# A change to a kernel

A Trainium2 kernel in Tile. Each change is traced through the code before it is run; then its result is given, and at the end why.

## The inputs

The reference program's inputs, by name, type and shape:

~~~text
x: float32 [4, 96, 56, 56]
L0_conv_w_qkv: float32 [144, 96]
L0_conv_w_proj: float32 [96, 48]
L0_conv_b_proj: float32 [96]
L1_conv_w_in: float32 [384, 96]
L1_conv_conv_w: float32 [192, 1, 3, 3]
L1_conv_conv_b: float32 [192]
L1_conv_x_proj_weight: float32 [8, 38, 192]
L1_conv_dt_projs_weight: float32 [8, 192, 6]
L1_conv_dt_projs_bias: float32 [8, 192]
L1_conv_A_logs: float32 [1536, 16]
L1_conv_Ds: float32 [1536]
L1_conv_ln_w: float32 [192]
L1_conv_ln_b: float32 [192]
L1_conv_w_out: float32 [96, 192]
L2_conv_w1: float32 [192, 96]
L2_conv_b1: float32 [192]
L2_conv_w2: float32 [96, 192]
L2_conv_b2: float32 [96]
L2_conv_ln_w: float32 [96]
L2_conv_ln_b: float32 [96]
L3_conv_in_proj_w: float32 [384, 96]
L3_conv_conv_w: float32 [192, 1, 3, 3]
L3_conv_conv_b: float32 [192]
L3_conv_x_proj_w: float32 [4, 38, 192]
L3_conv_dt_proj_w: float32 [4, 192, 6]
L3_conv_dt_proj_b: float32 [4, 192]
L3_conv_A_log: float32 [4, 192, 16]
L3_conv_Ds: float32 [4, 192]
L3_conv_ln_g: float32 [192]
L3_conv_ln_b: float32 [192]
L3_conv_c1_w: float32 [384, 192, 1, 1]
L3_conv_c1_b: float32 [384]
L3_conv_bn1_g: float32 [384]
L3_conv_bn1_b: float32 [384]
L3_conv_bn1_m: float32 [384]
L3_conv_bn1_v: float32 [384]
L3_conv_c2_w: float32 [384, 1, 3, 3]
L3_conv_c2_b: float32 [384]
L3_conv_bn2_g: float32 [384]
L3_conv_bn2_b: float32 [384]
L3_conv_bn2_m: float32 [384]
L3_conv_bn2_v: float32 [384]
L3_conv_c3_w: float32 [96, 384, 1, 1]
L3_conv_c3_b: float32 [96]
L3_conv_se1_w: float32 [48, 96]
L3_conv_se1_b: float32 [48]
L3_conv_se2_w: float32 [96, 48]
L3_conv_se2_b: float32 [96]
~~~

## The kernel

This version passes the check below. Parts that the changes do not touch are left out, as marked.

~~~python
from contextlib import ExitStack, contextmanager
import numpy as np
import concourse.bass as bass
import concourse.tile as tile
from concourse import mybir
from concourse.masks import make_identity
F32 = mybir.dt.float32
AF = mybir.ActivationFunctionType
ALU = mybir.AluOpType
AX = mybir.AxisListType
PSUM = bass.MemoryType.PSUM
DRAM = bass.MemoryType.DRAM
B, C, H, W = 4, 96, 56, 56
L = H * W
CH = 448
NCH = L // CH
HEADS, HD = 3, 16
DI, NS, R = 192, 16, 6
NB = DI // 64
NPAIR = B // 2
FF = 2 * DI
WIN = 7
KT = 112
NKT = L // KT
# ... lines 25 to 27 left out
def flat(t):
    return t.rearrange("p a b -> p (a b)")
# ... lines 30 to 32 left out
def spread(ap, n):
    p, c = ap.shape
    return ap.unsqueeze(1).to_broadcast([p, n, c])
@contextmanager
def in_order(tc):
    traced = tc.nc.cur_bb.bb.instructions
    first = traced[-1]
    yield
    start = next(k for k in reversed(range(len(traced))) if traced[k] is first) + 1
    last = {}
    for i in traced[start:]:
        if i.engine in last:
            tc.add_manual_dep(
                i, last[i.engine].name,
                mybir.DependencyInfo(mybir.DependencyClass.NoSync, mybir.DependencyReason.DATA),
                reason="in_order",
            )
        last[i.engine] = i
class Net:
    def __init__(self, ctx, tc, d):
        self.tc, self.nc, self.d = tc, tc.nc, d
        nc = self.nc
        cp = ctx.enter_context(tc.tile_pool(name="const", bufs=1))
        self.ident = cp.tile([128, 128], F32, name="ident")
# ... lines 57 to 59 left out
        self.eps = cp.tile([128, 1], F32, name="eps")
# ... lines 61 to 66 left out
    def group_norm(self, x, xn, sp, ps, tag):
        nc = self.nc
        st = sp.tile([C, NCH, 6], F32, name="gn_st")
        for c in range(NCH):
            nc.vector.bn_stats(st[:, c, :], x[:, c * CH : (c + 1) * CH])
        mv = sp.tile([C, 2], F32, name="gn_mv")
# ... lines 73 to 85 left out
        rs = sp.tile([C, 1], F32, name="gn_rs")
        nc.vector.reciprocal(rs, sd)
        nc.vector.tensor_scalar(xn, x, mg, rs, ALU.subtract, ALU.mult)
    def layer0(self, xin, xout):
        nc, tc = self.nc, self.tc
        scale = C ** -0.5
# ... lines 92 to 94 left out
        LEAD = 160
        pairs = (0, 1), (2, 3)
        with ExitStack() as cx:
            wp = cx.enter_context(tc.tile_pool(name="l0w", bufs=1))
            s1 = cx.enter_context(tc.tile_pool(name="l0b", bufs=1))
            ss = cx.enter_context(tc.tile_pool(name="l0s", bufs=2))
            psA = cx.enter_context(tc.tile_pool(name="l0pA", bufs=1, space=PSUM))
# ... lines 102 to 118 left out
            for b in range(B):
                x = s1.tile([128, L], F32, name="x", tag="qa", bufs=2)
                (nc.sync if b % 2 == 0 else nc.scalar).dma_start(x[:C], xin[b])
                xn = s1.tile([128, L], F32, name=f"xn{b}")
# ... lines 123 to 137 left out
            def project(h, c):
                if c == 0:
                    qas.append(s1.tile([128, L], F32, name="qa", bufs=2))
                    kas.append(s1.tile([128, L], F32, name="ka", bufs=2))
                cs = slice(c * CH, (c + 1) * CH)
# ... lines 143 to 195 left out
            def gathered(s):
                h, qc, t = s
                nk = n128[t][1]
                if t == 0:
                    sc["acc"] = psA.tile([128, 512], F32, name="acc")
                for bs in pairs:
                    for i, b in enumerate(bs):
                        nc.tensor.matmul(
                            sc["acc"][rows[b], :CH], va[:nk, t, h, b, :], sc[s, bs][:nk, i],
                            start=t == 0, stop=t == NT - 1,
                        )
            def finish(h, qc):
                cs = slice(qc * CH, (qc + 1) * CH)
                a = ss.tile([128, CH], F32, name="a")
                nc.vector.tensor_copy(a, sc["acc"][:, :CH])
# ... lines 211 to 224 left out
                xs = []
# ... lines 226 to 243 left out
            with in_order(tc):
                sc = {}
                ended = []
# ... lines 247 to 251 left out
                for n, u in enumerate(units[:LEAD]):
                    ps = []
                    for bs in pairs:
                        if places % 3 < 2:
                            p = psE.tile([128, 2, 512], F32, name="s")
                            two = [p[:, 0], p[:, 1]]
                            ps.append((bs[0], p))
                        else:
                            two = [bank() for _ in bs]
# ... lines 261 to 264 left out
                    for b, p in ps:
                        largest(u, b, p)
                    if ended:
                        into_row(*ended.pop())
                    if u[2] == NCH - 1:
                        of_tile(*u[:2])
                        ended.append(u[:2])
# ... lines 272 to 276 left out
                tiles = LEAD // NCH
                done = iter(())
# ... lines 279 to 282 left out
                for at in range(len(steps) + 1):
                    new = steps[at + 1] if at + 1 < len(steps) else None
                    old = steps[at - 1] if at > 0 else None
                    one_pair, other = pairs if at % 2 == 0 else pairs[::-1]
                    if new is not None and new[2] == 0:
                        q1 = (new[1] + 1) * CH
                        assert tiles - len(ended) >= new[0] * NT + -(-q1 // 128)
                    first = [b for b in other if at_u[b] < len(units)]
                    second = [b for b in one_pair[at // 2 % 2 :][:1] if at_u[b] < len(units)]
                    for bs, more in ((one_pair, first), (other, second)):
                        if new is not None:
                            weigh(new, bs)
                        ps = [bank() for _ in more]
                        for b, p in zip(more, ps):
# ... lines 297 to 299 left out
                        for b, p in zip(more, ps):
                            largest(units[at_u[b]], b, p)
                            at_u[b] += 1
                        if old is not None and (bs == one_pair) == bool(first):
                            gathered(old)
                            if old[2] == 0 and old[1] == 0:
                                h = old[0]
                                tag = {"tag": "xn0"} if h == HEADS - 1 else {}
                                aos.append(s1.tile([128, L], F32, name=f"ao{h}", **tag))
                            if old[2] == NT - 1:
                                done = finish(*old[:2])
                                next(done)
                    if ended:
                        into_row(*ended.pop(0))
                    if tiles < len(units) // NCH and min(at_u) >= (tiles + 1) * NCH:
                        t = divmod(tiles, NT)
                        of_tile(*t)
                        ended.append(t)
                        tiles += 1
                    next(done, None)
                    r = at - NCH * NT - 4
                    if r >= 0 and r % 6 == 0 and r < 6 * NCH:
                        project(2, r // 6)
                for _ in done:
                    pass
    def padded(self, pool):
        nc = self.nc
        two = [pool.tile([128, H + 2, W + 2], F32, name=f"xp{i}") for i in range(2)]
        for xp in two:
            nc.gpsimd.memset(xp[:, 0, :], 0.0)
            nc.gpsimd.memset(xp[:, H + 1, :], 0.0)
# ... lines 331 to 352 stand in the diff
                    p = ps.tile([128, 512], F32, name="d")
                    q = p[:, :CH].rearrange("p (h w) -> p h w", w=W)
                    for k in range(on_pe):
                        nc.tensor.matmul(q, old["dg"][:, k, :], tap(k), start=k == 0, stop=k == on_pe - 1)
                if now is not None:
                    now["fill"](c, now["xp"][:, 1 + 8 * c : 9 + 8 * c, 1 : W + 1])
                if old is not None:
# ... lines 360 to 365 stand in the diff
            {o: dram.tile([128, NB, L], F32, name=f"l1u{pr}{o}") for o in orders} for pr in range(NPAIR)
        ]
        xs = [dram.tile([C, L], F32, name=f"l1x{b}") for b in range(B)]
        with ExitStack() as cx:
            wp = cx.enter_context(tc.tile_pool(name="iw", bufs=1))
            sp = cx.enter_context(tc.tile_pool(name="ib", bufs=2))
            s1 = cx.enter_context(tc.tile_pool(name="i1", bufs=1))
            ss = cx.enter_context(tc.tile_pool(name="is", bufs=2))
            ps = cx.enter_context(tc.tile_pool(name="ip", bufs=4, space=PSUM))
            win = self.load(wp, "l1_win")
            cw = self.load(wp, "l1_cw")
            cb = self.load(wp, "l1_cb")
            two = self.padded(s1)
            xn = []
            for b in range(B):
                x = s1.tile([C, L], F32, name=f"xn{b}")
                (nc.sync if b % 2 == 0 else nc.scalar).dma_start(x, xin[b])
                xn.append(x)
            def normalise(b):
                self.group_norm(xn[b], xn[b], ss, ps, "p")
                nc.sync.dma_start(xs[b], xn[b])
            def tile_of(pr, j):
                kept = {}
                def fill(c, dst):
                    p = ps.tile([128, 512], F32, name="p")
                    for half in range(2):
                        nc.tensor.matmul(
                            p[64 * half : 64 * half + 64, :CH], win[:, 64 * j : 64 * j + 64],
                            xn[2 * pr + half][:, c * CH : (c + 1) * CH], start=True, stop=True,
                        )
                    nc.scalar.copy(dst, p[:, :CH].rearrange("p (h w) -> p h w", w=W))
                def cols(parts):
                    cv = kept["cv"]
                    if parts[0] == 0:
                        kept["t"] = sp.tile([128, W, H], F32, name="t", bufs=3)
                    for i in parts:
                        nc.scalar.copy(
                            kept["t"][:, 8 * i : 8 * i + 8, :], view(cv, 8 * i, [[1, 8], [W, H]])
                        )
                    if parts[-1] == NCH - 1:
                        nc.sync.dma_start(us[pr]["cols"][:, j, :], flat(kept["t"]))
                def ended(c, p):
                    if c == 0:
                        kept["cv"] = sp.tile([128, H, W], F32, name="cv")
                    nc.scalar.activation(
                        kept["cv"][:, 8 * c : 8 * c + 8, :], p, AF.Silu, bias=cb[:, j : j + 1]
                    )
                    if last:
                        last[0]((c,))
                    if c < NCH - 1:
                        return
                    cv = kept["cv"]
                    nc.sync.dma_start(us[pr]["rows"][:, j, :], flat(cv))
                    dup = s1.tile([128, H, 2 * W], F32, name="dup")
                    nc.gpsimd.tensor_copy(dup[:, :, 0:W], cv)
                    nc.gpsimd.tensor_copy(dup[:, :, W : 2 * W], cv)
                    for o, at in (("diag", 1), ("anti", -1)):
                        t = sp.tile([128, W, H], F32, name="t", bufs=3)
                        nc.gpsimd.tensor_copy(
                            t, view(dup, 0 if at > 0 else W, [[1, W], [2 * W + at, H]])
# ... lines 426 to 432 stand in the diff
                    normalise(b)
                self.convolve([tile_of(pr, j) for pr in range(NPAIR) for j in range(NB)], two, sp, ps)
                last[0](tuple(range(NCH)))
        return us, xs
    def scans(self, us, dram, ks):
        nc, tc = self.nc, self.tc
        ng = 4
        ngrp = NS // ng
        nk = len(ks)
        NT = 32
        NC = CH // NT
        NC2 = NC // 2
        twice = [o in ("diag", "anti") for o, _ in ks]
        ys = [dram.tile([B, (1 + t) * L, DI], F32, name=f"l1y{k}") for k, t in enumerate(twice)]
        with in_order(tc), ExitStack() as cx:
            wp = cx.enter_context(tc.tile_pool(name="sw", bufs=1))
            st1 = cx.enter_context(tc.tile_pool(name="sst", bufs=2))
            bp = cx.enter_context(tc.tile_pool(name="sbig", bufs=6))
            hp = cx.enter_context(tc.tile_pool(name="sh", bufs=6))
            p2 = cx.enter_context(tc.tile_pool(name="s2", bufs=2))
            pse = cx.enter_context(tc.tile_pool(name="spe", bufs=3, space=PSUM))
            pst = cx.enter_context(tc.tile_pool(name="spt", bufs=2, space=PSUM))
            psy = cx.enter_context(tc.tile_pool(name="spy", bufs=1, space=PSUM))
# ... lines 456 to 459 left out
            nc.vector.tensor_scalar(na, na, -1.0, None, ALU.mult)
            def wide():
                return pst.tile([128, 2, 512], F32, name="t")
            chunks = []
            for pr in range(NPAIR):
                for k, (o, rev) in enumerate(ks):
                    for i in range(NCH):
                        chunks.append(dict(
                            pr=pr, k=k, src=us[pr][o], rev=rev, i=i, c=NCH - 1 - i if rev else i,
                        ))
            states = {}
            def prepare(s):
                k, c = s["k"], s["c"]
                u = p2.tile([128, NB, CH], F32, name="u", bufs=3)
                nc.sync.dma_start(u, s["src"][:, :, c * CH : (c + 1) * CH])
                s["u"] = u
                yield
                yield
# ... lines 478 to 483 left out
                nc.scalar.copy(xd, p[:, :CH])
# ... lines 485 to 488 left out
                yield
# ... lines 490 to 495 left out
                yield
                yield
# ... lines 498 to 518 left out
            def fetch(s):
                g = len(s["bm"])
                t = bp.tile([128, ng, CH], F32, name="bm")
                for half in range(2):
                    row = s["bc"][half, g * ng : (g + 1) * ng, :]
                    nc.sync.dma_start(
                        t[64 * half : 64 * half + 64],
                        bass.AP(row.tensor, row.offset, [[0, 64], [CH, ng], [1, CH]]),
                    )
                s["bm"].append(t)
# ... lines 529 to 556 left out
            def turned(p, h):
                s, j, g = p
                t = wide()
                q = s["q", j, g]
                for c in range(NC2):
                    nc.tensor.transpose(
                        flat(t)[:, 128 * c : 128 * c + 128],
                        view(q, h * NC2 + c, [[NC, 128]]), self.ident,
                    )
                s["t", j, g, h] = t
# ... lines 567 to 571 left out
            def outputs(p, h):
# ... lines 573 to 617 left out
            coming = iter(())
            for at in range(len(pieces) + 1):
                p = pieces[at] if at < len(pieces) else None
                old = pieces[at - 1] if at > 0 else None
                new = pieces[at + 1] if at + 1 < len(pieces) else None
                turn = at % per
                if p is not None and turn == 0:
# ... lines 625 to 629 left out
                    coming = prepare(nxt) if nxt is not None else iter(())
# ... lines 631 to 670 left out
    def norm_rows(self, acc, lng, lnb, ss):
        nc = self.nc
        st = ss.tile([KT, 4, 6], F32, name="st")
        mv = ss.tile([KT, 4, 2], F32, name="mv")
        for i in range(4):
            nc.vector.bn_stats(st[:, i, :], acc[:, i, :])
            nc.vector.bn_aggr(mv[:, i, :], st[:, i, :])
        sd = ss.tile([KT, 4], F32, name="sd")
        nc.scalar.activation(sd, mv[:, :, 1], AF.Sqrt, bias=self.eps[:KT])
        rs = ss.tile([KT, 4], F32, name="rs")
        nc.vector.reciprocal(rs, sd)
        for i in range(4):
            nc.vector.tensor_scalar(
                acc[:, i, :], acc[:, i, :], mv[:, i, 0:1], rs[:, i : i + 1],
                ALU.subtract, ALU.mult,
            )
        nc.vector.tensor_tensor(acc, acc, spread(lng, 4), ALU.mult)
        nc.vector.tensor_tensor(acc, acc, spread(lnb, 4), ALU.add)
    def layer1(self, xin, xout, dram):
        nc, tc = self.nc, self.tc
        us, xs = self.into_scan(xin, dram, ("rows", "cols", "diag", "anti"))
        ks = [(o, rev) for two in (("rows", "cols"), ("diag", "anti")) for rev in (0, 1) for o in two]
        ys = self.scans(us, dram, ks)
        with ExitStack() as cx:
            wp = cx.enter_context(tc.tile_pool(name="ow", bufs=1))
            sp = cx.enter_context(tc.tile_pool(name="ob", bufs=2))
            ss = cx.enter_context(tc.tile_pool(name="os", bufs=3))
            ps = cx.enter_context(tc.tile_pool(name="op", bufs=3, space=PSUM))
            psz = cx.enter_context(tc.tile_pool(name="oz", bufs=2, space=PSUM))
            wz = wp.tile([C, DI], F32, name="wz")
            nc.sync.dma_start(wz, self.d["l1_win"][:, DI : 2 * DI])
            lng, lnb = (self.load_rows(wp, f"l1_{n}") for n in ("lnw", "lnb"))
# ... lines 703 to 712 left out
            four = [KT, 4, DI]
            for b in range(B):
                pr, half = divmod(b, 2)
                xn = sp.tile([C, L], F32, name="xn")
                nc.sync.dma_start(xn, xs[b])
                for t0 in range(0, NKT, 4):
                    cs = slice(t0 * KT, (t0 + 4) * KT)
                    u = ss.tile([128, NB, CH], F32, name="u")
                    nc.sync.dma_start(u, us[pr]["rows"][:, :, cs])
                    yk = []
                    for k, (o, rev) in enumerate(ks):
                        y = ss.tile(four, F32, name=f"y{k}", bufs=2)
                        src = ys[k][b]
# ... lines 726 to 747 left out
                    acc = yk[0]
# ... lines 749 to 753 left out
                    for i in range(4):
                        at = (t0 + i) * KT
# ... lines 756 to 761 left out
                        p = ps.tile([128, 512], F32, name="pn")
# ... lines 763 to 770 left out
                    p = ps.tile([128, 512], F32, name="pn")
# ... lines 772 to 777 left out
    def layer2(self, xin, xout):
        nc, tc = self.nc, self.tc
        with ExitStack() as cx:
            wp = cx.enter_context(tc.tile_pool(name="l2w", bufs=1))
            sp = cx.enter_context(tc.tile_pool(name="l2b", bufs=2))
            s1 = cx.enter_context(tc.tile_pool(name="l21", bufs=1))
            ss = cx.enter_context(tc.tile_pool(name="l2s", bufs=2))
# ... lines 785 to 787 left out
            w1, b1, w2, b2, lnw, lnb = (
# ... lines 789 to 795 left out
            for b in range(B):
# ... lines 797 to 802 left out
                for c in range(NCH):
                    cs = slice(c * CH, (c + 1) * CH)
# ... lines 805 to 826 left out
                    rs = ss.tile([C, CH], F32, name="rn")
# ... lines 828 to 841 left out
                for i in range(NKT):
                    t0, t1 = max(0, i - 4), min(NKT - 1, i + 4)
# ... lines 844 to 847 left out
                    qs = slice(i * KT, (i + 1) * KT)
# ... lines 849 to 873 left out
                    dg = ss.tile([KT, KT], F32, name="dg")
# ... lines 875 to 890 left out
                for c in range(NCH):
                    cs = slice(c * CH, (c + 1) * CH)
                    hid = ss.tile([C, 2, CH], F32, name="hid")
                    for a in range(2):
                        p = misc()
                        nc.tensor.matmul(
                            p[:C, :CH], w1[:, a * C : (a + 1) * C], enh[:, cs], start=True, stop=True
                        )
                        nc.scalar.activation(hid[:, a, :], p[:C, :CH], AF.Relu, bias=b1[:, a : a + 1])
# ... lines 900 to 903 left out
                    nc.vector.scalar_tensor_tensor(o, p[:C, :CH], b2, enh[:, cs], ALU.add, ALU.add)
                    nc.vector.tensor_tensor(o, o, x[:, cs], ALU.add)
                    nc.gpsimd.dma_start(xout[b][:, cs], o)
    def into_layer3(self, xin, dram):
        nc, tc = self.nc, self.tc
        xs = [dram.tile([C, L], F32, name=f"l3x{b}") for b in range(B)]
        us = {o: dram.tile([B, DI, L], F32, name=f"l3u{o}") for o in ("rows", "cols")}
        with ExitStack() as cx:
            wp = cx.enter_context(tc.tile_pool(name="iw", bufs=1))
            sp = cx.enter_context(tc.tile_pool(name="ib", bufs=2))
            s1 = cx.enter_context(tc.tile_pool(name="i1", bufs=1))
            ss = cx.enter_context(tc.tile_pool(name="is", bufs=2))
            ps = cx.enter_context(tc.tile_pool(name="ip", bufs=4, space=PSUM))
            win = self.load(wp, "l3_win")
            cw = self.load(wp, "l3_cw")
            cb = self.load(wp, "l3_cb")
            two = self.padded(s1)
            xn = []
            for b in range(B):
                x = s1.tile([C, L], F32, name=f"xn{b}")
                (nc.sync if b % 2 == 0 else nc.scalar).dma_start(x, xin[b])
                xn.append(x)
            def normalise(b):
                self.group_norm(xn[b], xn[b], ss, ps, "p")
                nc.sync.dma_start(xs[b], xn[b])
            def tile_of(pr, j):
                kept = {}
                def fill(c, dst):
                    p = ps.tile([128, 512], F32, name="p")
                    for half in range(2):
                        nc.tensor.matmul(
                            p[64 * half : 64 * half + 64, :CH], win[:, 64 * j : 64 * j + 64],
                            xn[2 * pr + half][:, c * CH : (c + 1) * CH], start=True, stop=True,
                        )
                    nc.scalar.copy(dst, p[:, :CH].rearrange("p (h w) -> p h w", w=W))
                def store(o, a):
                    for half in range(2):
                        nc.sync.dma_start(
                            us[o][2 * pr + half, 64 * j : 64 * j + 64, :],
                            flat(a[64 * half : 64 * half + 64]),
                        )
                def cols(parts):
                    cv = kept["cv"]
                    if parts[0] == 0:
                        kept["t"] = sp.tile([128, W, H], F32, name="t")
                    for i in parts:
                        nc.scalar.copy(
                            kept["t"][:, 8 * i : 8 * i + 8, :], view(cv, 8 * i, [[1, 8], [W, H]])
                        )
                    if parts[-1] == NCH - 1:
                        store("cols", kept["t"])
                def ended(c, p):
                    if c == 0:
                        kept["cv"] = sp.tile([128, H, W], F32, name="cv")
                    nc.scalar.activation(
                        kept["cv"][:, 8 * c : 8 * c + 8, :], p, AF.Silu, bias=cb[:, j : j + 1]
                    )
                    if last:
                        last[0]((c,))
# ... lines 963 to 969 stand in the diff
                    normalise(b)
                self.convolve([tile_of(pr, j) for pr in range(NPAIR) for j in range(NB)], two, sp, ps)
                last[0](tuple(range(NCH)))
        return xs, us
    def cumulative(self, us, dram):
        nc, tc = self.nc, self.tc
        NBK = 3
        TB = 31
        TW = NBK * TB
        TP = TW + 1
        nchk = (L + TW - 1) // TW
        ys = [dram.tile([B, L, DI], F32, name=f"l3y{k}") for k in range(4)]
        with in_order(tc), ExitStack() as cx:
            wp = cx.enter_context(tc.tile_pool(name="sw", bufs=1))
            p2 = cx.enter_context(tc.tile_pool(name="s2", bufs=2))
            big = cx.enter_context(tc.tile_pool(name="sbig", bufs=3))
            lntiny = wp.tile([128, 1], F32, name="lntiny")
            nc.vector.memset(lntiny, float(np.log(1e-12)))
            tera = wp.tile([96, 96], F32, name="tera")
            nc.vector.tensor_scalar(tera, self.ident[:96, :96], 1e12, None, ALU.mult)
            psz = cx.enter_context(tc.tile_pool(name="spz", bufs=1, space=PSUM))
            psq = cx.enter_context(tc.tile_pool(name="spq", bufs=2, space=PSUM))
            psm = cx.enter_context(tc.tile_pool(name="spm", bufs=1, space=PSUM))
# ... lines 993 to 1005 left out
            def prepare(ks, c):
                got = []
                for k in ks:
                    rev = k % 2
                    s0 = TW * c
                    tv = min(TW, L - s0)
                    t0 = L - s0 - tv if rev else s0
# ... lines 1013 to 1015 left out
                    src = us["rows" if k < 2 else "cols"]
                    for dh in range(2):
                        nc.sync.dma_start(
                            u[:, dh, :, off : off + tv],
                            src[:, 96 * dh : 96 * dh + 96, t0 : t0 + tv].rearrange("b d t -> d b t"),
                        )
                    got.append(dict(k=k, rev=rev, t0=t0, tv=tv, off=off, u=u))
                yield None
                yield None
                for s in got:
                    k, u = s["k"], s["u"]
                    p = misc()
                    for dh in range(2):
                        nc.tensor.matmul(
                            p[:32, : B * TP], xd[:, dh, k, :], u[:, dh].rearrange("p b t -> p (b t)"),
                            start=dh == 0, stop=dh == 1,
                        )
                    for b in range(B):
                        for dh in range(2):
# ... lines 1035 to 1084 left out
                nc.scalar.activation(
                    bt.rearrange("p h i n -> p (h i n)"), p[:, : 2 * NBK * NS], AF.Identity,
                    bias=rbias, scale=rmask,
# ... lines 1088 to 1091 left out
                for s in got:
# ... lines 1093 to 1099 left out
                    if c > 0:
                        old = tots[k]
# ... lines 1102 to 1142 left out
            coming = [iter(()), None]
# ... lines 1144 to 1178 left out
            def weights(st):
# ... lines 1180 to 1189 left out
                tr = tri[:, s["rev"], 0:TB].unsqueeze(1).to_broadcast([128, NS, TB])
# ... lines 1191 to 1219 left out
            def out(st):
# ... lines 1221 to 1227 left out
                nc.gpsimd.tensor_tensor(
                    view(y, 0, [[32, 3], [96, 2], [1, 32]]),
                    view(t, 0, [[512, 3], [256, 2], [1, 32]]), view(t, 32, [[512, 3], [256, 2], [1, 32]]),
                    ALU.add,
                )
                a, e = max(lo, s["off"]), min(lo + TB, s["off"] + s["tv"])
                at = s["t0"] + a - s["off"]
                for b in range(B):
                    nc.sync.dma_start(
                        ys[k][b, at : at + e - a, :], y[32 * b + a - lo : 32 * b + e - lo, :]
                    )
            todo = blocks()
            def draw():
                return [next(todo, None) for _ in range(2)]
            now, nxt = draw(), draw()
            for st in (*now, *nxt):
                zhalf(st, 0)
                zhalf(st, 1)
            for st in now:
                inverse(st)
            for st in now:
                phis(st)
            weights(now[0])
            into_sum(now[0])
            sums(now[0], 0)
            sums(now[0], 1)
            while now[0] is not None:
                third = draw()
                for i, st in enumerate(now):
                    coming_up = (now[1], nxt[0])[i]
# ... lines 1258 to 1260 left out
                    if coming_up is not None:
                        weights(coming_up)
# ... lines 1263 to 1273 left out
                    times(st, 3)
                    carry(st)
                    wide = tick()[1]
                    if third[i] is not None and not wide:
                        zhalf(third[i], 1)
                    if coming_up is not None:
                        sums(coming_up, 0)
                        sums(coming_up, 1)
                    if third[i] is not None and wide:
                        zhalf(third[i], 1)
                    tick()
                    out(st)
                now, nxt = nxt, third
        return ys
    def layer3(self, xin, xout, dram):
        nc, tc = self.nc, self.tc
        xs, us = self.into_layer3(xin, dram)
        ys = self.cumulative(us, dram)
        NM = FF // 128
# ... lines 1293 to 1304 stand in the diff
                nc.vector.tensor_tensor(dsum, dsum, ds[:, k, :], ALU.add)
            c1, c2, c3, c3b, se1, se1b, se2, se2b = (
                self.load(wp, f"l3_{n}") for n in ("c1", "c2", "c3", "c3b", "se1", "se1b", "se2", "se2b")
            )
            affine = []
            for n in ("bn1", "bn2"):
                bn = self.load(wp, f"l3_{n}")
                sc = wp.tile([128, NM], F32, name=f"{n}_sc")
                nc.scalar.activation(sc, bn[:, 4, :], AF.Sqrt, bias=self.eps)
                ri = wp.tile([128, NM], F32, name=f"{n}_ri")
                nc.vector.reciprocal(ri, sc)
                nc.vector.tensor_tensor(sc, ri, bn[:, 1, :], ALU.mult)
                sh = wp.tile([128, NM], F32, name=f"{n}_sh")
                nc.vector.tensor_tensor(sh, bn[:, 0, :], bn[:, 3, :], ALU.subtract)
                nc.vector.tensor_tensor(sh, sh, sc, ALU.mult)
# ... lines 1320 to 1403 stand in the diff
                nc.scalar.activation(gate, p[:C, 0:1], AF.Sigmoid, bias=se2b)
# ... lines 1405 to 1424 stand in the diff
        dram = ctx.enter_context(tc.tile_pool(name="dram", bufs=1, space=DRAM))
        x = [d["x"][b] for b in range(B)]
        for n in layers:
            if n == layers[-1]:
                xo = [d["out"][b] for b in range(B)]
            else:
                xo = [dram.tile([C, L], F32, name=f"x{n}{b}") for b in range(B)]
            if n % 2:
                (net.layer1 if n == 1 else net.layer3)(x, xo, dram)
            else:
                (net.layer0 if n == 0 else net.layer2)(x, xo)
            x = xo
def paired(a):
    a = a.reshape(NB, 64, *a.shape[1:]).swapaxes(0, 1)
    return np.concatenate([a, a], 0)
def constants():
    i = np.arange(C)
    group = (i[:, None] // 3 == i[None, :] // 3).astype(np.float32)
# ... lines 1443 to 1445 left out
    dy = 2 * (k // KT - 4) + k % KT // W - q // W
    dx = k % KT % W - q % W
# ... lines 1448 to 1456 left out
def layouts(inputs):
    f = {k: np.asarray(v) for k, v in inputs.items()}
    p0, p1, p2, p3 = "L0_conv_", "L1_conv_", "L2_conv_", "L3_conv_"
    d = {"x": f["x"].reshape(B, C, L)}
# ... lines 1461 to 1470 left out
    def scan_weights(lay, win, cw, cb, xp, dtw, dtb, alog, dsk):
        nk = xp.shape[0]
        d[lay + "_win"] = win.T
        d[lay + "_cw"] = paired(cw.reshape(DI, 9))
        d[lay + "_cb"] = paired(cb)
        a = np.zeros((2, 64, NB, nk, 2, 64), np.float32)
        t = xp.reshape(nk, R + 2 * NS, NB, 64).transpose(3, 2, 0, 1)
# ... lines 1478 to 1504 left out
    xp = f[p3 + "x_proj_w"].reshape(4, R + 2 * NS, 2, 96).transpose(3, 2, 0, 1)
# ... lines 1506 to 1525 left out
    for n, bias in (("bn1", "c1_b"), ("bn2", "c2_b")):
# ... lines 1527 to 1547 left out
~~~

## The check

Each version is built for the chip and then run in the instruction-level simulator with its race detector on. The run must end, and the outputs must be finite and agree with the reference within bounds. A version can fail by a data race, a semaphore race, a deadlock, NaN or inf, wrong values, a read of memory that it has not written, or a refusal by the build. The simulator fills memory that was never written with NaN and refuses most reads of bytes that still belong to an earlier tile. Tile gives a tile its slot at its first write; tiles of one tag take their slots in the order in which the code first writes them, while other ready work may be reordered; a deadlock over slots is found when the kernel is built.

## Change 1, to the kernel above

~~~diff
--- before.py
+++ after.py
@@ -331,22 +331,22 @@
             nc.gpsimd.memset(xp[:, 1 : H + 1, 0:1], 0.0)
             nc.gpsimd.memset(xp[:, 1 : H + 1, W + 1 : W + 2], 0.0)
         return two
-    def convolve(self, tiles, two, sp, ps):
+    def convolve(self, tiles, two, sp, ps, before=lambda: None, beside=lambda: None):
         nc = self.nc
-        on_pe = 4
         for j in range(len(tiles) + 1):
             now = tiles[j] if j < len(tiles) else None
             old = tiles[j - 1] if j > 0 else None
             if now is not None:
                 now["xp"] = two[j % 2]
-                dg = now["dg"] = sp.tile([128, on_pe, 128], F32, name="dg")
-                for k in range(on_pe):
+                dg = now["dg"] = sp.tile([128, 4, 128], F32, name="dg")
+                for k in range(now["on_pe"]):
                     nc.vector.tensor_scalar(
                         dg[:, k, :], self.ident, now["weights"][:, k : k + 1], None, ALU.mult
                     )
             for c in range(NCH):
+                before()
                 if old is not None:
-                    xp, w = old["xp"], old["weights"]
+                    xp, w, on_pe = old["xp"], old["weights"], old["on_pe"]
                     def tap(k):
                         y = 8 * c + k // 3
                         return xp[:, y : y + 8, k % 3 : k % 3 + W]
@@ -360,6 +360,7 @@
                     for k in range(on_pe, 9):
                         nc.vector.scalar_tensor_tensor(q, tap(k), w[:, k : k + 1], q, ALU.mult, ALU.add)
                     old["ended"](c, q)
+                beside()
     def into_scan(self, xin, dram, orders):
         nc, tc = self.nc, self.tc
         us = [
@@ -426,7 +427,7 @@
                         )
                         nc.sync.dma_start(us[pr][o][:, j, :], flat(t))
                     last[:] = [cols]
-                return dict(weights=cw[:, j, :], fill=fill, ended=ended)
+                return dict(weights=cw[:, j, :], on_pe=4, fill=fill, ended=ended)
             with in_order(tc):
                 last = []
                 for b in range(B):
@@ -963,7 +964,7 @@
                     if c == NCH - 1:
                         store("rows", kept["cv"])
                         last[:] = [cols]
-                return dict(weights=cw[:, j, :], fill=fill, ended=ended)
+                return dict(weights=cw[:, j, :], on_pe=4, fill=fill, ended=ended)
             with in_order(tc):
                 last = []
                 for b in range(B):
@@ -1293,12 +1294,19 @@
         with ExitStack() as cx:
             wp = cx.enter_context(tc.tile_pool(name="ow", bufs=1))
             ga = cx.enter_context(tc.tile_pool(name="og", bufs=1))
-            ps = cx.enter_context(tc.tile_pool(name="op", bufs=3, space=PSUM))
+            sp = cx.enter_context(tc.tile_pool(name="ob", bufs=2))
+            s1 = cx.enter_context(tc.tile_pool(name="o1", bufs=1))
+            ss = cx.enter_context(tc.tile_pool(name="os", bufs=2))
+            ps = cx.enter_context(tc.tile_pool(name="op", bufs=2, space=PSUM))
             psz = cx.enter_context(tc.tile_pool(name="oz", bufs=1, space=PSUM))
-            psd = cx.enter_context(tc.tile_pool(name="od", bufs=3, space=PSUM))
+            pst = cx.enter_context(tc.tile_pool(name="ot", bufs=2, space=PSUM))
+            psd = cx.enter_context(tc.tile_pool(name="od", bufs=2, space=PSUM))
             wz = wp.tile([C, DI], F32, name="wz")
             nc.sync.dma_start(wz, self.d["l3_win"][:, DI : 2 * DI])
             lng, lnb, ds = (self.load_rows(wp, n) for n in ("l3_lnw", "l3_lnb", "l3_d"))
+            wg = wp.tile([C, DI], F32, name="wg")
+            nc.vector.tensor_tensor(wg, wz, lng[:C], ALU.mult)
+            nc.vector.tensor_tensor(wz, wz, lnb[:C], ALU.mult)
             dsum = wp.tile([KT, DI], F32, name="dsum")
             nc.vector.tensor_tensor(dsum, ds[:, 0, :], ds[:, 1, :], ALU.add)
             for k in (2, 3):
@@ -1320,84 +1328,138 @@
                 nc.vector.tensor_tensor(sh, sh, bn[:, 2, :], ALU.add)
                 affine.append((sc, sh))
             (s1c, s1h), (s2c, s2h) = affine
-            def gathered(b, g, sp, ss):
-                xn = sp.tile([C, L], F32, name="xn")
-                nc.sync.dma_start(xn, xs[b])
-                for t0 in range(0, NKT, 4):
-                    four = [KT, 4, DI]
-                    yk = []
-                    for k in range(4):
-                        y = ss.tile(four, F32, name=f"y{k}")
-                        if k < 2:
-                            src = ys[k][b, t0 * KT : (t0 + 4) * KT, :].rearrange("(t p) d -> p t d", p=KT)
-                            nc.sync.dma_start(y, src)
-                        else:
-                            for r in range(2):
-                                src = ys[k][b].rearrange("(w h) d -> w h d", h=H)[
-                                    :, 2 * t0 + r : 2 * t0 + r + 7 : 2, :
-                                ]
-                                nc.sync.dma_start(y[r * W : (r + 1) * W], src)
-                        yk.append(y)
-                    acc = yk[0]
-                    for k in (1, 2, 3):
-                        nc.vector.tensor_tensor(acc, acc, yk[k], ALU.add)
-                    nc.vector.tensor_tensor(acc, acc, spread(dsum, 4), ALU.add)
-                    self.norm_rows(acc, lng, lnb, ss)
-                    z = psz.tile([KT, 4, 256], F32, name="z")
+            gs = {}
+            four = [KT, 4, DI]
+            def fetch(b, c):
+                t0 = 4 * c
+                ys_ = []
+                for k in range(4):
+                    y = ss.tile(four, F32, name=f"y{k}")
+                    if k < 2:
+                        src = ys[k][b, t0 * KT : (t0 + 4) * KT, :].rearrange("(t p) d -> p t d", p=KT)
+                        nc.sync.dma_start(y, src)
+                    else:
+                        for r in range(2):
+                            src = ys[k][b].rearrange("(w h) d -> w h d", h=H)[
+                                :, 2 * t0 + r : 2 * t0 + r + 7 : 2, :
+                            ]
+                            nc.sync.dma_start(y[r * W : (r + 1) * W], src)
+                    ys_.append(y)
+                xn = ss.tile([C, CH], F32, name="xn")
+                nc.sync.dma_start(xn, xs[b][:, c * CH : (c + 1) * CH])
+                return dict(b=b, c=c, ys=ys_, xn=xn)
+            def added(q):
+                y = q["ys"]
+                nc.gpsimd.tensor_tensor(y[0], y[0], y[1], ALU.add)
+                nc.gpsimd.tensor_tensor(y[2], y[2], y[3], ALU.add)
+                nc.gpsimd.tensor_tensor(y[0], y[0], y[2], ALU.add)
+                nc.gpsimd.tensor_tensor(y[0], y[0], spread(dsum, 4), ALU.add)
+            def statistics(q):
+                acc = q["ys"][0]
+                st = ss.tile([KT, 4, 6], F32, name="st")
+                mv = q["mv"] = ss.tile([KT, 4, 2], F32, name="mv")
+                for i in range(4):
+                    nc.vector.bn_stats(st[:, i, :], acc[:, i, :])
+                    nc.vector.bn_aggr(mv[:, i, :], st[:, i, :])
+                rs = q["rs"] = ss.tile([KT, 4], F32, name="rs")
+                nc.scalar.activation(rs, mv[:, :, 1], AF.Sqrt, bias=self.eps[:KT])
+            def normalised(q):
+                acc, rs, mv = q["ys"][0], q["rs"], q["mv"]
+                z = q["z"] = psz.tile([KT, 4, 256], F32, name="z")
+                for i in range(4):
+                    nc.tensor.matmul(
+                        z[:, i, :DI], q["xn"][:, i * KT : (i + 1) * KT], wg, start=True, stop=True
+                    )
+                nc.vector.reciprocal(rs, rs)
+                nm = ss.tile([KT, 4], F32, name="nm")
+                nc.vector.scalar_tensor_tensor(nm, mv[:, :, 0], -1.0, rs, ALU.mult, ALU.mult)
+                for i in range(4):
+                    nc.scalar.activation(
+                        acc[:, i, :], acc[:, i, :], AF.Identity,
+                        bias=nm[:, i : i + 1], scale=rs[:, i : i + 1],
+                    )
+            def gated(q):
+                acc = q["ys"][0]
+                nc.vector.tensor_tensor(acc, acc, q["z"][:, :, :DI], ALU.mult)
+            def turned(q):
+                b, c, acc = q["b"], q["c"], q["ys"][0]
+                if c == 0:
+                    gs[b] = sp.tile([96, 2, L], F32, name="g")
+                for dh in range(2):
+                    p = pst.tile([128, 512], F32, name="tr")
+                    nc.tensor.matmul(
+                        p[:96, :CH], wz[:, 96 * dh : 96 * dh + 96], q["xn"], start=True, stop=False
+                    )
                     for i in range(4):
-                        at = (t0 + i) * KT
-                        nc.tensor.matmul(z[:, i, :DI], xn[:, at : at + KT], wz, start=True, stop=True)
-                    nc.vector.tensor_tensor(acc, acc, z[:, :, :DI], ALU.mult)
+                        nc.tensor.matmul(
+                            p[:96, i * KT : (i + 1) * KT], acc[:, i, 96 * dh : 96 * dh + 96],
+                            self.ident[:KT, :KT], start=False, stop=i == 3,
+                        )
+                    nc.scalar.copy(gs[b][:, dh, c * CH : (c + 1) * CH], p[:96, :CH])
+            def gathered(b):
+                qs = [fetch(b, 0), fetch(b, 1)]
+                added(qs[0])
+                for c in range(NCH + 1):
+                    if c < NCH:
+                        statistics(qs[c])
+                    if c > 0:
+                        turned(qs[c - 1])
+                    yield
+                    if c == NCH:
+                        return
+                    normalised(qs[c])
+                    if c + 1 < NCH:
+                        added(qs[c + 1])
+                    yield
+                    gated(qs[c])
+                    if c + 2 < NCH:
+                        qs.append(fetch(b, c + 2))
+                    yield
+            t2 = {}
+            def tile_of(b, m):
+                def fill(c, dst):
+                    p = ps.tile([128, 512], F32, name="pn")
                     for dh in range(2):
-                        p = ps.tile([128, 512], F32, name="pn")
-                        for i in range(4):
-                            nc.tensor.transpose(
-                                p[:96, i * KT : (i + 1) * KT], acc[:, i, 96 * dh : 96 * dh + 96],
-                                self.ident[:KT, :KT],
-                            )
-                        nc.scalar.copy(g[:, dh, t0 * KT : (t0 + 4) * KT], p[:96, : 4 * KT])
-            def bottleneck(b, g, sp, s1, ss):
-                x = s1.tile([C, L], F32, name="x")
-                nc.sync.dma_start(x, xin[b])
-                t2 = s1.tile([128, NM, L], F32, name="t2")
-                def tile_of(m):
-                    def fill(c, dst):
-                        p = ps.tile([128, 512], F32, name="pn")
-                        for dh in range(2):
-                            nc.tensor.matmul(
-                                p[:, :CH], c1[:, dh, m * 128 : (m + 1) * 128],
-                                g[:, dh, c * CH : (c + 1) * CH], start=dh == 0, stop=dh == 1,
-                            )
-                        nc.scalar.activation(
-                            dst, p[:, :CH].rearrange("p (h w) -> p h w", w=W),
-                            AF.Relu, bias=s1h[:, m : m + 1], scale=s1c[:, m : m + 1],
-                        )
-                    def ended(c, p):
-                        nc.scalar.activation(
-                            t2[:, m, c * CH : (c + 1) * CH], flat(p),
-                            AF.Relu, bias=s2h[:, m : m + 1], scale=s2c[:, m : m + 1],
-                        )
-                    return dict(weights=c2[:, m, :], fill=fill, ended=ended)
-                two = self.padded(s1)
-                with in_order(tc):
-                    self.convolve([tile_of(m) for m in range(NM)], two, sp, psd)
+                        nc.tensor.matmul(
+                            p[:, :CH], c1[:, dh, m * 128 : (m + 1) * 128],
+                            gs[b][:, dh, c * CH : (c + 1) * CH], start=dh == 0, stop=dh == 1,
+                        )
+                    nc.scalar.activation(
+                        dst, p[:, :CH].rearrange("p (h w) -> p h w", w=W),
+                        AF.Relu, bias=s1h[:, m : m + 1], scale=s1c[:, m : m + 1],
+                    )
+                def ended(c, p):
+                    if c == 0:
+                        t2[b, m] = s1.tile([128, L], F32, name=f"t2{m}")
+                    nc.scalar.activation(
+                        t2[b, m][:, c * CH : (c + 1) * CH], flat(p),
+                        AF.Relu, bias=s2h[:, m : m + 1], scale=s2c[:, m : m + 1],
+                    )
+                return dict(weights=c2[:, m, :], on_pe=(3, 2, 3)[m], fill=fill, ended=ended)
+            def closing(b):
                 t3 = s1.tile([C, L], F32, name="t3")
                 sums = ss.tile([C, NCH], F32, name="sums")
+                yield
                 for c in range(NCH):
                     cs = slice(c * CH, (c + 1) * CH)
                     p = ps.tile([128, 512], F32, name="pn")
                     for m in range(NM):
-                        nc.tensor.matmul(p[:C, :CH], c3[:, m, :], t2[:, m, cs], start=m == 0, stop=m == NM - 1)
+                        nc.tensor.matmul(
+                            p[:C, :CH], c3[:, m, :], t2[b, m][:, cs], start=m == 0, stop=m == NM - 1
+                        )
                     nc.scalar.activation(
                         t3[:, cs], p[:C, :CH], AF.Identity, bias=c3b, accum_out=sums[:, c : c + 1]
                     )
+                    yield
                 mean = ss.tile([C, 1], F32, name="mean")
                 nc.vector.tensor_reduce(mean, sums, AX.X, ALU.add)
                 nc.vector.tensor_scalar(mean, mean, 1.0 / L, None, ALU.mult)
+                yield
                 p = ps.tile([128, 512], F32, name="pn")
                 nc.tensor.matmul(p[: DI // 4, 0:1], se1, mean, start=True, stop=True)
                 h1 = ss.tile([DI // 4, 1], F32, name="h1")
                 nc.scalar.activation(h1, p[: DI // 4, 0:1], AF.Relu, bias=se1b)
+                yield
                 p = ps.tile([128, 512], F32, name="pn")
                 nc.tensor.matmul(p[:C, 0:1], se2, h1, start=True, stop=True)
                 gate = ss.tile([C, 1], F32, name="gate")
@@ -1405,20 +1467,29 @@
                 nc.vector.tensor_scalar(gate, gate, 1.0, None, ALU.add)
                 for c in range(NCH):
                     cs = slice(c * CH, (c + 1) * CH)
-                    o = ss.tile([C, CH], F32, name="o")
-                    nc.vector.scalar_tensor_tensor(o, t3[:, cs], gate, x[:, cs], ALU.mult, ALU.add)
+                    o = ss.tile([C, CH], F32, name="o", bufs=3)
+                    nc.sync.dma_start(o, xin[b][:, cs])
+                    yield
+                    nc.vector.scalar_tensor_tensor(o, t3[:, cs], gate, o, ALU.mult, ALU.add)
                     nc.gpsimd.dma_start(xout[b][:, cs], o)
-            for b in range(B):
-                g = ga.tile([96, 2, L], F32, name="g")
-                with ExitStack() as c2x:
-                    sp = c2x.enter_context(tc.tile_pool(name="ob", bufs=1))
-                    ss = c2x.enter_context(tc.tile_pool(name="os", bufs=3))
-                    gathered(b, g, sp, ss)
-                with ExitStack() as c2x:
-                    sp = c2x.enter_context(tc.tile_pool(name="tb", bufs=2))
-                    s1 = c2x.enter_context(tc.tile_pool(name="t1", bufs=1))
-                    ss = c2x.enter_context(tc.tile_pool(name="ts", bufs=3))
-                    bottleneck(b, g, sp, s1, ss)
+            two = self.padded(s1)
+            def ending():
+                for b in range(B):
+                    coming = closing(b - 1) if b > 0 else iter(())
+                    for _ in range(NM * NCH):
+                        next(coming, None)
+                        yield
+            ends = ending()
+            outputs = (x for b in range(1, B) for x in gathered(b))
+            with in_order(tc):
+                for _ in gathered(0):
+                    pass
+                self.convolve(
+                    [tile_of(b, m) for b in range(B) for m in range(NM)], two, sp, psd,
+                    lambda: next(ends, None), lambda: next(outputs, None),
+                )
+                for _ in closing(B - 1):
+                    pass
 def network(tc, d, layers=(0, 1, 2, 3)):
     with ExitStack() as ctx:
         net = Net(ctx, tc, d)
~~~

### Trace

1. The hunks, in order.
- `convolve`: gains `before()` and `beside()` per chunk; `on_pe` per tile; tag `dg` fixed at [128,4,128].
- `into_scan`, `into_layer3`: pass `on_pe=4`.
- `layer3` pools: `ob` (2), `o1` (1), `os` (2) live for all four images; PSUM `op` 2, `oz` 1, `ot` 2, `od` 2; new `wg`; `wz` scaled by `lnb`.
- `gathered` becomes a generator of stages; tags `y0..y3`, `xn`, `st`, `mv`, `rs`, `nm`, `z`, `tr`, `g`; adds move to GpSimd; transposes become accumulating matmuls.
- `tile_of(b, m)`: tags `t20..t22` with one slot, `on_pe=(3,2,3)`.
- `closing` becomes a generator; `o` (3 slots) is loaded from `xin`.
- Driver: one `in_order` block, 12 conv tiles, `ends` on `before`, `outputs` on `beside`.

2. PSUM. `pn` 2 banks, `z` [112,4,256] fp32 is 4 KiB, 2 banks, `tr` 2, `d` 2. The total is 8 of 8 banks.

3. SBUF per partition, in bytes.
- `ob`: `g` 2·3136·4 = 25088, ×2 = 50176; `dg` 2048×2 = 4096.
- `o1`: `xp` 58·58·4 = 13456, ×2 = 26912; `t20..t22` 37632; `t3` 12544.
- `os`: four `y` 3072×2 each = 24576; `xn` 3584; `o` 5376; small tiles under 1000.
- That sums to about 165900.
- `ow`: `wz`, `wg`, `lng`, `lnb`, `dsum` 768 each, `ds` 3072, `c1` 3072, `c3` 1152, the rest small: about 13000.
About 175 KiB plus `const` (partly left out) stands against the roughly 208 KiB usable that the Trainium skill's page "SBUF — State Buffer" gives. The margin is near 30 KiB.

4. Algebra. Old: (n·lng + lnb)·(xnᵀwz). `lng` holds replicated rows, as `spread(lng, 4)` shows, so `wg = wz·lng[:C]` scales columns, with 96 ≤ KT = 112 rows available. `wg` is traced before the in-place write of `wz`, so it reads the unscaled weights. New: n·(xnᵀwg), transposed, plus (wz·lnb)ᵀxn. The two agree. `nm = -mean·rs` with `scale=rs` gives (acc − mean)·rs. The sum of four `y` plus `dsum` is unchanged.

5. Accumulation in `turned`. The `start=True` matmul writes `p[:96, :448]`. By the Trainium skill's page "PSUM — Partial Sum Buffer", it clears the bank's bits on quadrants 0–2 and sets them on the columns written. The four `start=False` matmuls cover columns 0–111 up to 336–447 on those partitions, so each adds. lhsT [112,96] against `ident[:112,:112]` gives [96,112]. All operands are fp32 in SBUF. The GpSimd adds touch only SBUF; `gated` has one PSUM input.

6. Timeline. Call n = 7j + c runs from 0 to 90. `gathered` yields 3·7 + 1 = 22 times. `gathered(0)` runs first, whole. `gathered(1)` takes `beside` calls 0–21, `gathered(2)` 22–43, `gathered(3)` 44–65. Within one generator `turned(c−1)` falls on step 3c: chunk 0 at step 3, chunk 6 at step 21.

7. Is `gs[b]` written before `fill` reads it? Tile (b,0) is j = 3b.
- b=1: fill chunk 0 at n=21 needs the write from n=3; chunk 6 at n=27 needs n=21.
- b=2: writes at 25, 28, …, 43; fills at 42–48; chunk 6 is written at 43 and read at 48.
- b=3: writes at 47, …, 62, 65; fills at 63–69; chunk 5 at 62 against 68, chunk 6 at 65 against 69.
`gs[b]` exists as a name from step 3 of each generator, before the first fill. Every read follows its write.

8. Slots of `g` (2). `g2` is first written at n=25 and needs `g0`, last read by tile j=2 at n=20. `g3` is first written at 47 and needs `g1`, last read at j=5, n=41. Both releases precede the writes in trace order.

9. `closing(b)` pacing. `ending` gives 21 calls per image, so `closing(b−1)` starts at n=21b. Its yields: 1 + 7 + 1 + 1 + 7 = 17, and an 18th call issues the last store. 18 ≤ 21, so nothing is cut off. For `closing(0)`: n=21 names tiles; n=22+c reads `t2[0,m][:, chunk c]`. `t2[0,2]` chunk c comes from `ended` of old tile j−1=2 at n=21+c, one call earlier. At n=21 nothing is read. The last read, chunk 6, is at n=28 against a write at 27.

10. Does the single slot of `t20` lock? `t2[1,0]` is first written by `ended(0)` at j=4, n=28. `before()` at n=28 traces the last matmul on `t2[0,0]` ahead of it. That matmul needs a `pn` slot and `t2[0,2]` chunk 6, both from earlier instructions. The release therefore depends on nothing after the write. `t21` (n=35) and `t22` (n=42) have more room. The names `t2[b,m]` are keyed by image, so no closing reads the wrong one. `closing(3)` runs after j=12 has ended tile 11.

11. `t3` (one slot): `closing(0)` last reads it at n=38, `closing(1)` first writes at 43. `o`: load for chunk c precedes the yield, and the vector op and GpSimd store follow on the next call, before the load of c+1. `scalar_tensor_tensor(o, t3, gate, o)` reads what that load wrote. The slot for chunk 3 waits on the store of chunk 0, traced three calls before.

12. Slots of `y*`, `xn` (2 each). `fetch(c+2)` is traced after `gated(c)` and needs the slots of chunk c. `y1..y3` are free after `added(c)`. `y0` and `xn` are still read by `turned(c)`, which is traced one step later. Is this a cycle? The sync queue holds at the `y0` load until the PE finishes `turned(c)`. Those matmuls need `gated(c)`, `tr` slots and earlier PE work. PE work traced between the two points is one conv chunk: `closing` matmuls, taps, `fill`. Besides the weights, these need `dg`, `xp`, `gs`, `t2`, `mean`, `h1`, `pn`, `d`, none loaded by sync here. A `d` slot is freed by vector taps and `ended` of two chunks earlier. An `o` load stuck behind the fetch blocks a vector op traced one call after it. That op sits after `gated(c)` and after the taps the PE needs: the load is in `before` at n+1, `turned(c)` in `beside` at n+1, the op in `before` at n+2. An `o` load at n precedes the fetch. No cycle forms.

13. `added(c+1)` at the middle step needs `fetch(c+1)`, released by `turned(c−1)` in the previous step. Across images, `fetch(b,0)` needs chunk 5's slot and `fetch(b,1)` chunk 6's; `turned(6)` is the last step of the previous generator. `z` is rewritten in `normalised(c+1)` after `gated(c)`. `mv`, `rs`, `nm` rotate by two and are read within their chunk.

14. `dg`. With `on_pe` 3 or 2, rows k < `on_pe` are written and only those are read by `old["dg"][:, k, :]`; vector taps run from `on_pe` to 8, using the old tile's count. Layers 1 and 3's input stages keep 4 and empty hooks. The `xp` borders are set once by `padded` and `fill` writes only interiors. The unused pool `ga` allocates no tile.

15. Weighing. No certain fault was found. The riskiest access is the load in `fetch(b, c + 2)` into slots that `turned` frees later; it closes because `turned(qs[c - 1])` needs nothing from the blocked sync queue. Next is `t20` at n=28, closed by `before()` standing first in the chunk loop. Residual risks are a slot deadlock, then space. The version should pass.

Verdict before the run: it passes the check (chance of passing: 77 in 100).

### Result

The version passed the check.

## Why change 1 passed

A near version read memory that it had not written, or went out of bounds:

~~~text
RuntimeError: Attempt to read data for sbuf tensor g_187734 (id: 11797) accessed memory that's potentially conflicting with
  - cm_184484 (line 1065, 
~~~

From that version to this one:

~~~diff
--- before.py
+++ after.py
@@ -332,5 +332,5 @@
             nc.gpsimd.memset(xp[:, 1 : H + 1, W + 1 : W + 2], 0.0)
         return two
-    def convolve(self, tiles, two, sp, ps, beside=lambda: None):
+    def convolve(self, tiles, two, sp, ps, before=lambda: None, beside=lambda: None):
         nc = self.nc
         for j in range(len(tiles) + 1):
@@ -345,4 +345,5 @@
                     )
             for c in range(NCH):
+                before()
                 if old is not None:
                     xp, w, on_pe = old["xp"], old["weights"], old["on_pe"]
@@ -1473,21 +1474,21 @@
                     nc.gpsimd.dma_start(xout[b][:, cs], o)
             two = self.padded(s1)
-            work = [iter(()), iter(())]
-            turn = [0]
-            def beside():
-                b, r = divmod(turn[0], NM * NCH)
-                if r == 0:
-                    work[0] = gathered(b + 1) if b + 1 < B else iter(())
-                    work[1] = closing(b - 1) if b > 0 else iter(())
-                turn[0] += 1
-                for w in work[::-1]:
-                    next(w, None)
+            def ending():
+                for b in range(B):
+                    coming = closing(b - 1) if b > 0 else iter(())
+                    for _ in range(NM * NCH):
+                        next(coming, None)
+                        yield
+            ends = ending()
+            outputs = (x for b in range(1, B) for x in gathered(b))
             with in_order(tc):
                 for _ in gathered(0):
                     pass
-                self.convolve([tile_of(b, m) for b in range(B) for m in range(NM)], two, sp, psd, beside)
-                for w in work:
-                    for _ in w:
-                        pass
+                self.convolve(
+                    [tile_of(b, m) for b in range(B) for m in range(NM)], two, sp, psd,
+                    lambda: next(ends, None), lambda: next(outputs, None),
+                )
+                for _ in closing(B - 1):
+                    pass
 def network(tc, d, layers=(0, 1, 2, 3)):
     with ExitStack() as ctx:
~~~

The place that decides is the pacing of `gathered`. It yields 3·7 + 1 = 22 times, and `turned(qs[6])` is traced only on the 22nd `next`, while an image has `NM * NCH` = 21 chunk calls. The line `outputs = (x for b in range(1, B) for x in gathered(b))` runs each generator to its end. Chunk 6 of `gs[1]`, `gs[2]` and `gs[3]` is written at calls 21, 43 and 65 and first read by `fill` at calls 27, 48 and 69.

The near version replaced `work[0]` whenever `r == 0` in `divmod(turn[0], NM * NCH)`, that is after 21 steps. The last `turned` was dropped for images 1 to 3, so columns 2688–3135 of `g` were never written. The message names a read of `g_187734` conflicting with `cm_184484`. `fill` is the only printed reader of `g`, and its first read of unwritten columns is tile (1, 0) at chunk 6, call 27; `gs[1]` is the first tile in the second `g` slot and those bytes still belong to an older tile. `cm` is not in the printed code.

The step count comes from the code; the refusal of another tile's bytes is the simulator's rule. On a chip that read would likely feed stale data into the `c1` matmuls (not run).

The trace in hindsight. The forecast was right. Steps 6 and 7 decided it: 22 yields per `gathered`, chained whole, each write of `gs[b]` ahead of its read. Step 15 ranked the slot waits as riskiest, while the near version broke on this pacing. Step 11 is false in "traced three calls before": the store of chunk 0 is traced two calls before the load of chunk 3. Step 10 is false in one detail: the last matmul on `t2[0,0]` is the `m == 0` one and does not read `t2[0,2]`, which only the `m == 2` matmul needs; its conclusion stands. Step 4 inferred replicated rows in `lng` from `spread`, with `load_rows` left out; step 3 guessed weight sizes and `const`. The pass settles the slot-deadlock and space doubts. The near version advanced `closing` from `beside` and still built, so the `t20` slot did not depend on `before()` alone.

To carry over. When a change interleaves generator stages through a per-chunk hook, count each generator's `next` calls up to its last traced instruction against the calls the driver grants before replacing it. Then place each chunk's write against its first read by call number.
